# Transformer layer with causal rotary attention and a mixture of experts

A Trainium2 kernel in raw Bass, and a series of changes to it. Each change is traced through the code, then its result is given.

The kernel runs in phases, each an `nc.Block` in which every engine has its own instruction stream, ordered by semaphores. `project` goes over sixteen chunks of 512 tokens with one set of buffers per chunk parity `u`, and stores three-part bf16 queries and keys to `parts_dram` and values to `v_dram`. A flag, `bounded`, selects `attend`, which takes the exponential without a maximum, or `attend_unbounded`, which subtracts one; both write to `att_dram`, while the expert weights are loaded and split. `experts` then adds the output projection, normalises, routes and runs eight experts per chunk. PSUM is one eight-bank tensor shared out by bank number, and several semaphores start with `LEAD` = 2 credits so that the first rounds pass.

## The inputs

The reference program's inputs, by name, type and shape:

~~~text
L0_attn_x: float32 [4, 2048, 256]
L0_attn_Wq: float32 [256, 256]
L0_attn_Wk: float32 [256, 256]
L0_attn_Wv: float32 [256, 256]
L0_attn_Wo: float32 [256, 256]
L0_attn_bo: float32 [256]
L0_ffn_w1: float32 [8, 256, 128]
L0_ffn_b1: float32 [8, 128]
L0_ffn_w2: float32 [8, 128, 256]
L0_ffn_b2: float32 [8, 256]
L0_ffn_centroids: float32 [8, 256]
L0_ffn_w_route: float32 [8, 256]
~~~

## The kernel

This version passes the check below. Parts that the changes do not touch are left out, as marked.

~~~python
from contextlib import ExitStack
from types import SimpleNamespace
import concourse.bass as bass
from concourse import mybir
F32 = mybir.dt.float32
BF16 = mybir.dt.bfloat16
F32R = mybir.dt.float32r
I32 = mybir.dt.int32
ALU = mybir.AluOpType
ACT = mybir.ActivationFunctionType
AX = mybir.AxisListType
P = 128
B, N, D = 4, 2048, 256
H, HD = 16, 16
E, F = 8, 128
CH = 512
NC = N // CH
NCH = B * NC
TT = CH // P
KD = D // P
JH = 4
NG = H // JH
NKB = N // P
R = 6
QPART = (0, 0, 1, 1, 0, 2)
KPART = (0, 1, 0, 1, 2, 0)
PRODUCTS = ((0, 0), (0, 1), (1, 0))
SCORE_BOUND = 60.0
WEIGHT_BOUND = 1e6
LEAD = 2
def done(n):
    return n + 1 + LEAD
def two_before(n):
    return n - 1 + LEAD
def wait_alone(eng, semaphore, value, passed):
    eng.wait_ge(semaphore, value)
    eng.sem_inc(passed, 1)
def where(eng, flag, value):
    return eng.If(eng.value_load(flag[0:1, 0:1], min_val=0, max_val=1) == value)
def layer_kernel(nc, x, wqkv, wo, bo, w1, b1, w2, b2, lowest, cent, wr, cos, sin, tri, causal, head_mask, ident, out):
    ctx = ExitStack()
    with ctx:
        def sb(name, shape, dt=F32):
            return ctx.enter_context(nc.sbuf_tensor(name, shape, dt))
        def sem(name):
            return ctx.enter_context(nc.semaphore(name))
        parts_dram = nc.dram_tensor("parts_dram", (3, 2, B, D, N), BF16, kind="Internal").ap()
        v_dram = nc.dram_tensor("v_dram", (B, P, NG, NKB, JH * 2 * HD), F32, kind="Internal").ap()
        att_dram = nc.dram_tensor("att_dram", (NCH, D, CH), F32, kind="Internal").ap()
        bank = ctx.enter_context(nc.psum_tensor("bank", [P, 8, CH], F32))
# ... lines 51 to 63 left out
        with ExitStack() as s4:
            experts(nc, s4, x, weights, shared, ident_sb, bank, att_dram, out)
def load_const(nc, ctx, sb, sem, ident, ident_sb):
    loaded = sem("ident_loaded")
    with nc.Block() as block:
        @block.sync
        def _(sp):
            sp.dma_start(ident_sb[:], ident).then_inc(loaded, 16)
            sp.wait_ge(loaded, 16)
HEADS_WORDS = JH * N + NKB * JH * 2 * HD
def heads_buffers(sb, sem, u, memory=None):
    memory = memory or sb(f"b_heads{u}", [P, HEADS_WORDS])
    half = JH * N // 2
# ... lines 77 to 79 left out
LOADS = 2 * R + 1
def load_heads(sp, heads, parts_dram, v_dram, b, g):
    for to, picked, q in ((heads.q, QPART, 0), (heads.k, KPART, 1)):
        for r, part in enumerate(picked):
            sp.dma_start(to[r * HD:(r + 1) * HD, :, :],
                         parts_dram[part, q, bass.ds(b, 1), g * JH * HD:(g + 1) * JH * HD, :]
                         .rearrange("o (j d) t -> d (o j) t", d=HD)).then_inc(heads.loaded, 16)
    sp.dma_start(heads.v.rearrange("p k j r -> p (k j r)"),
                 v_dram[bass.ds(b, 1), :, g].rearrange("o p k r -> (o p) (k r)")).then_inc(heads.loaded, 16)
def project(nc, ctx, x, wqkv, cos, sin, head_mask, ident_sb, bank, parts_dram, v_dram, heads, bounded):
    def sb(name, shape, dt=F32):
        return ctx.enter_context(nc.sbuf_tensor(name, shape, dt))
    def sem(name):
        return ctx.enter_context(nc.semaphore(name))
    NT = 2 * KD
# ... lines 95 to 134 left out
    xn_ready = sem("a_xn_ready")
    xnT_summed = sem("a_xnT_summed")
    xnT_high_ready = sem("a_xnT_high_ready")
    xnT_ready = sem("a_xnT_ready")
    w_high_ready = sem("a_w_high_ready")
    w_ready = sem("a_w_ready")
    qk_summed = sem("a_qk_summed")
    v_summed = sem("a_v_summed")
    v_ready = sem("a_v_ready")
    q_step = sem("a_q_step")
    qk_read = [sem("a_q_read"), sem("a_k_read")]
    rope_step = sem("a_rope_step")
    rot_ready = [sem("a_q_rot_ready"), sem("a_k_rot_ready")]
    part0_ready = sem("a_part0_ready")
    rest_ready = sem("a_rest_ready")
    part1_ready = sem("a_part1_ready")
    part2_ready = sem("a_part2_ready")
    LN_STEPS, ROPE_STEPS = 2, 2
    def over_chunks(body, meanwhile=None):
        def run(eng):
            with eng.Fori(0, B - 1) as b:
                for c in range(NC):
                    body(eng, b, c, NC)
            for c in range(NC):
                body(eng, B - 1, c, NC - 1 - c)
                if c == 1 and meanwhile:
                    meanwhile(eng)
        return run
    def halves(b, c):
        return b * (NC // 2) + c // 2 + 1
    with nc.Block() as block:
        @block.sync
        def _(sp):
            def load_x(n, u):
                sp.dma_start(x_sb[u][:], x[bass.ds(n * CH, CH), :].rearrange("(t p) d -> p t d", p=P))\
                  .then_inc(x_loaded[u], 16)
            load_x(0, 0)
            sp.dma_start(w_in[:], wqkv.rearrange("(k p) n -> p k n", p=P)).then_inc(weights_loaded, 16)
            sp.dma_start(cos_sb[:], cos).then_inc(weights_loaded, 16)
            sp.dma_start(sin_sb[:], sin).then_inc(weights_loaded, 16)
            load_x(1, 1)
            sp.dma_start(head_sb[:], head_mask).then_inc(head_loaded, 16)
            sp.wait_ge(xn_ready, 1 + LEAD)
            load_x(2, 0)
            def preload(sp):
                for u in range(2):
                    sp.wait_ge(parts_stored[u], 16 * 6 * (NC // 2 + 1))
                    sp.wait_ge(v_stored[u], 16 * TT * (NC // 2 + 1))
                load_heads(sp, heads, parts_dram, v_dram, 0, 0)
            def body(sp, b, c, ahead):
                n, u = b * NC + c, c % 2
                if ahead >= 3:
                    wait_alone(sp, xn_ready, done(n) + 1, passed)
                    load_x(n + 3, 1 - u)
                wait_alone(sp, v_ready, done(n), passed)
                for t in range(TT):
                    sp.dma_start(v_dram[bass.ds(b, 1), :, :, c * TT + t, :].rearrange("o p g r -> p (o g) r"),
                                 v_sb[u][:, t].rearrange("p (g j) r -> p g (j r)", g=NG)).then_inc(v_stored[u], 16)
                for q in range(2):
                    wait_alone(sp, part2_ready, done(n) * 2 - 1 + q, passed)
                    for i in range(3):
                        sp.dma_start(parts_dram[i, q, bass.ds(b, 1), :, c * CH:(c + 1) * CH]
                                     .rearrange("o (k p) t -> p (o k) t", p=P),
                                     parts[u][:, i, KD * q:KD * (q + 1)]).then_inc(parts_stored[u], 16)
            over_chunks(body, preload)(sp)
            for u in range(2):
                sp.wait_ge(v_stored[u], 16 * TT * (NCH // 2 + 1))
                sp.wait_ge(parts_stored[u], 16 * 6 * (NCH // 2 + 1))
        @block.tensor
        def _(pe):
            def transposes(n, u):
                pe.wait_ge(xn_ready, done(n))
                pe.wait_ge(xnT_ready, done(n) - 1)
                for k in range(KD):
                    for t in range(TT):
                        mm = pe.transpose(bank[:, k, t * P:(t + 1) * P], xn[u][:, t, k * P:(k + 1) * P], ident_sb[:])
                mm.then_inc(xnT_summed, 1)
            pe.sem_inc(xnT_summed, LEAD)
            pe.wait_ge(weights_loaded, 48)
            for t in range(NT):
# ... lines 215 to 220 left out
            pe.wait_ge(gram_step, 1)
            def body(pe, b, c, ahead):
                n, u = b * NC + c, c % 2
                pe.wait_ge(xnT_ready, done(n))
# ... lines 225 to 249 left out
        def _(act):
# ... lines 251 to 264 left out
            def turned(n, u):
                act.wait_ge(xnT_summed, done(n))
                nc.scalar.copy(xnT[u][0][:], bank[:, 0:KD, :]).then_inc(xnT_high_ready, 1)
# ... lines 268 to 287 left out
            part(1, 0, 0, 0)
            def body(act, b, c, ahead):
                n, u = b * NC + c, c % 2
                if ahead >= 2:
# ... lines 292 to 309 left out
        def _(pool):
            nc.gpsimd.memset(eps[:], 1e-5).then_inc(consts_set, 1)
            pool.sem_inc(part2_ready, LEAD * 2)
            pool.sem_inc(rot_ready[1], 1)
            for u in range(2):
                nc.gpsimd.memset(v_sb[u][:, :, :, HD:2 * HD], 1.0).then_inc(consts_set, 1)
                pool.sem_inc(parts_stored[u], 16 * 6)
                pool.sem_inc(v_stored[u], 16 * TT)
            def rests(n, u, q):
                of = slice(KD * q, KD * (q + 1))
                pool.wait_ge(part0_ready, n * 2 + q + 1)
                nc.gpsimd.tensor_tensor(rest[:, of], rot[u][:, of], parts[u][:, 0, of],
                                        ALU.subtract).then_inc(rest_ready, 1)
            def last_part(n, u, q):
                of = slice(KD * q, KD * (q + 1))
                pool.wait_ge(part1_ready, n * 2 + q + 1)
                nc.gpsimd.tensor_tensor(parts[u][:, 2, of], rest[:, of], parts[u][:, 1, of],
                                        ALU.subtract).then_inc(part2_ready, 1)
            def beginning(n, u):
                rests(n, u, 0)
                pool.wait_ge(halves_ready, n + 2)
                nc.gpsimd.tensor_tensor(rot[u][:, KD:], cosed[1][:], swapped[1][:], ALU.add).then_inc(rot_ready[1], 1)
                last_part(n, u, 0)
            beginning(0, 0)
            def body(pool, b, c, ahead):
                n, u = b * NC + c, c % 2
                rests(n, u, 1)
                last_part(n, u, 1)
                if ahead >= 1:
                    beginning(n + 1, 1 - u)
            over_chunks(body)(pool)
        @block.vector
        def _(dve):
# ... lines 343 to 399 left out
            nc.vector.tensor_reduce(limits[:, 0:2], row_sums[:].rearrange("p (q k) -> p q k", q=2), AX.X, ALU.max)\
              .then_inc(gram_step, 1)
            def body(dve, b, c, ahead):
                n, u = b * NC + c, c % 2
                if ahead >= 2:
# ... lines 405 to 412 left out
                rotate(n, u, c, 1)
            over_chunks(body)(dve)
            dve.wait_ge(limits_turned, 1)
            nc.vector.tensor_reduce(largest[:], bank[0:1, 0, 0:3 * P].rearrange("p (j r) -> p j r", j=3), AX.X, ALU.max)\
              .then_inc(gram_step, 1)
            dve.wait_ge(gram_step, 5)
            nc.vector.tensor_tensor(within[:, 0:1], largest[:, 0:1], largest[:, 1:2], ALU.mult)
            nc.vector.tensor_scalar(within[:, 1:2], largest[:, 2:3], WEIGHT_BOUND, None, ALU.is_le).then_inc(gram_step, 1)
            dve.wait_ge(gram_step, 6)
            nc.vector.tensor_scalar(largest[:, 0:1], within[:, 0:1], (SCORE_BOUND * HD / D) ** 2, None, ALU.is_le)\
              .then_inc(gram_step, 1)
            dve.wait_ge(gram_step, 7)
            nc.vector.tensor_tensor(bounded[:], largest[:, 0:1], within[:, 1:2], ALU.mult).then_inc(gram_step, 1)
            dve.wait_ge(gram_step, 8)
def expert_weights(sb, sem):
    wo_in = sb("c_wo_in", [P, KD, D])
    w1_in = sb("c_w1_in", [P, KD, E, F])
    w2_in = sb("c_w2_in", [P, E, D])
    wo_sb = [sb(f"c_wo{i}", [P, KD, D], F32R) for i in range(2)]
    bo_sb = sb("c_bo", [P, TT, D])
    w1_sb = [sb(f"c_w1{i}", [P, KD, E, F], F32R) for i in range(2)]
    b1_sb = sb("c_b1", [P, E])
    w2_sb = [sb(f"c_w2{i}", [P, E, D], F32R) for i in range(2)]
    b2_in = sb("c_b2_in", [3 * E, D])
    lowest_sb = sb("c_lowest", [3 * E, 1])
    b2_high = sb("c_b2_high", [3 * E, D], F32R)
    b2_sb = sb("c_b2", [3 * E, D], F32R)
    cent_sb = sb("c_cent", [E, D])
    cent_sq = sb("c_cent_sq", [E, D])
    cent_n = sb("c_cent_n", [E, 1])
    cent_s = sb("c_cent_s", [E, 1])
    cent_half = sb("c_cent_half", [E, 1])
    wr_sb = sb("c_wr", [E, D])
    loaded = sem("c_weights_loaded")
    cent_loaded = sem("c_cent_loaded")
    cent_step = sem("c_cent_step")
    half_set = sem("c_cent_half_set")
    cent_rooted = sem("c_cent_rooted")
    high_ready = sem("c_weights_high_ready")
    low_ready = sem("c_weights_low_ready")
    def load(sp, tri_sb, tri, tri_loaded, wo, bo, w1, b1, w2, b2, lowest, cent, wr):
        sp.dma_start(cent_sb[:], cent).then_inc(cent_loaded, 16)
        sp.dma_start(tri_sb[:], tri).then_inc(tri_loaded, 16)
        transfers = [(wr_sb[:], wr), (wo_in[:], wo.rearrange("(k p) n -> p k n", p=P)),
                     (w1_in[:, 0], w1[:, 0:P, :].rearrange("e p f -> p e f")),
                     (w1_in[:, 1], w1[:, P:D, :].rearrange("e p f -> p e f")), (b1_sb[:], b1),
                     (w2_in[:], w2.rearrange("e f d -> f e d")), (lowest_sb[:], lowest)]
        transfers += [(b2_in[r * E:(r + 1) * E, :], b2) for r in range(3)]
        transfers += [(bo_sb[:, t], bo.partition_broadcast(P)) for t in range(TT)]
        for to, source in transfers:
            sp.dma_start(to, source).then_inc(loaded, 16)
        load.count = len(transfers)
    def prepare(nc, dve):
        dve.wait_ge(cent_loaded, 16)
        nc.vector.tensor_tensor(cent_sq[:], cent_sb[:], cent_sb[:], ALU.mult).then_inc(cent_step, 1)
        dve.wait_ge(cent_step, 1)
        nc.vector.tensor_reduce(cent_n[:], cent_sq[:], AX.X, ALU.add).then_inc(cent_step, 1)
        dve.wait_ge(loaded, 16 * load.count)
        nc.vector.tensor_copy(wo_sb[0][:], wo_in[:])
        nc.vector.tensor_copy(w1_sb[0][:], w1_in[:])
        nc.vector.tensor_copy(w2_sb[0][:], w2_in[:])
        nc.vector.tensor_copy(b2_high[:], b2_in[:]).then_inc(high_ready, 1)
        dve.wait_ge(high_ready, 1)
        nc.vector.tensor_tensor(wo_sb[1][:], wo_in[:], wo_sb[0][:].bitcast(F32), ALU.subtract)
        nc.vector.tensor_tensor(w1_sb[1][:], w1_in[:], w1_sb[0][:].bitcast(F32), ALU.subtract)
        nc.vector.tensor_tensor(w2_sb[1][:], w2_in[:], w2_sb[0][:].bitcast(F32), ALU.subtract)
        nc.vector.scalar_tensor_tensor(out=b2_sb[:], in0=b2_high[:].bitcast(F32), scalar=lowest_sb[:, 0:1], in1=b2_in[:],
                                       op0=ALU.mult, op1=ALU.add).then_inc(low_ready, 1)
        dve.wait_ge(cent_rooted, 1)
        nc.vector.tensor_scalar(cent_s[:], cent_s[:], 1e-12, None, ALU.max).then_inc(cent_rooted, 1)
        dve.wait_ge(cent_rooted, 2)
        nc.vector.reciprocal(cent_n[:], cent_s[:]).then_inc(cent_step, 1)
        dve.wait_ge(cent_step, 3)
        nc.vector.tensor_scalar(cent_sb[:], cent_sb[:], cent_n[:, 0:1], None, ALU.mult).then_inc(cent_step, 1)
    def root(nc, pool):
        nc.gpsimd.memset(cent_half[:], 0.5).then_inc(half_set, 1)
        pool.wait_ge(half_set, 1)
        pool.wait_ge(cent_step, 2)
        nc.gpsimd.tensor_tensor(cent_s[:], cent_n[:], cent_half[:], ALU.pow).then_inc(cent_rooted, 1)
    return SimpleNamespace(wo=wo_sb, bo=bo_sb, w1=w1_sb, b1=b1_sb, w2=w2_sb, b2=b2_sb, cent=cent_sb, wr=wr_sb,
                           load=load, prepare=prepare, root=root)
def attend(nc, ctx, tri, bounded, bank, parts_dram, v_dram, att_dram, heads, weights, weight_sources):
    def sb(name, shape, dt=F32):
        return ctx.enter_context(nc.sbuf_tensor(name, shape, dt))
    def sem(name):
        return ctx.enter_context(nc.semaphore(name))
    groups = [heads, heads_buffers(sb, sem, 1)]
    q_sb, k_sb, v_sb = [x.q for x in groups], [x.k for x in groups], [x.v for x in groups]
    tri_sb = sb("b_tri", [P, 2, P])
    PB = 8
    probs = [sb(f"b_probs{i}", [P, 2, CH]) for i in range(PB)]
# ... lines 504 to 506 left out
    passed = sem("b_passed")
    tri_loaded = sem("b_tri_loaded")
    qkv_loaded = [x.loaded for x in groups]
    scores_summed = sem("b_scores_summed")
    probs_ready = sem("b_probs_ready")
    probs_masked = sem("b_probs_masked")
    steps_summed = sem("b_steps_summed")
    o_copied = sem("b_o_copied")
    norm_step = sem("b_norm_step")
    o_ready = sem("b_o_ready")
    o_stored = [sem(f"b_o_stored{i}") for i in range(2)]
    steps = [(c, kb) for c in range(NC) for kb in range((c + 1) * TT)]
    GS = len(steps)
    body_steps = [(u, c, kb) for u in range(2) for c, kb in steps]
    SB = len(body_steps)
    on_diagonal = [kb >= c * TT for _, c, kb in body_steps]
    MB = 2 * sum(on_diagonal)
    last_of_chunk = [kb == (c + 1) * TT - 1 for _, c, kb in body_steps]
    def slot(m):
        return bank[:, 2 * (m % 3):2 * (m % 3) + 2, :]
    def first_column(c, kb):
        return max(0, kb - c * TT) * P
    with nc.Block() as block:
        @block.sync
        def _(sp):
            weights.load(sp, tri_sb, tri, tri_loaded, *weight_sources)
            with where(sp, bounded, 1):
                def stores(b, g):
                    for c in range(NC):
                        k = c % 2
                        wait_alone(sp, o_ready, done(b * NG * NC + g * NC + c), passed)
                        for j in range(JH):
                            row = (g * JH + j) * HD
                            sp.dma_start(att_dram[bass.ds(b * NC + c, 1), row:row + HD, :].rearrange("o d t -> (o d) t"),
                                         o_norm[k][j * 2 * HD:j * 2 * HD + HD, :]).then_inc(o_stored[k], 16)
                for u in range(2):
                    sp.sem_inc(o_stored[u], 16 * JH)
                load_heads(sp, groups[1], parts_dram, v_dram, 0, 1)
                def sequence(b, last):
                    for g in range(NG):
                        stores(b, g)
                        if g + 2 < NG or not last:
                            wait_alone(sp, steps_summed, (b * NG + g + 1) * GS, passed)
                            load_heads(sp, groups[g % 2], parts_dram, v_dram, b + (g + 2) // NG, (g + 2) % NG)
                with sp.Fori(0, B - 1) as b:
                    sequence(b, False)
                sequence(B - 1, True)
                for k in range(2):
                    sp.wait_ge(o_stored[k], 16 * JH * (B * NG * NC // 2 + 1))
        @block.tensor
        def _(pe):
            with where(pe, bounded, 1):
                with pe.Fori(0, B * NG // 2) as i:
                    def scores(m):
                        u, c, kb = body_steps[m // 2]
                        if m % (2 * GS) == 0:
                            pe.wait_ge(qkv_loaded[u], 16 * LOADS * (i + 1))
                        if m >= 3:
                            pe.wait_ge(probs_ready, i * 2 * SB + m - 2)
                        off = first_column(c, kb)
                        for h in range(2):
                            j = 2 * (m % 2) + h
                            mm = pe.matmul(slot(m)[:, h, off:CH], k_sb[u][:, j, kb * P:(kb + 1) * P],
                                           q_sb[u][:, j, c * CH + off:(c + 1) * CH], start=True, stop=True)
                        mm.then_inc(scores_summed, 1)
                    def outputs(n):
                        u, c, kb = body_steps[n]
                        if on_diagonal[n]:
                            pe.wait_ge(probs_masked, i * MB + 2 * sum(on_diagonal[:n + 1]))
                        else:
                            pe.wait_ge(probs_ready, i * 2 * SB + 2 * n + 2)
                        if kb == 0:
                            pe.wait_ge(o_copied, two_before(i * 2 * NC + u * NC + c))
                        off = first_column(c, kb)
                        for j in range(JH):
                            mm = pe.matmul(bank[2 * HD * j:2 * HD * (j + 1), 6 + c % 2, off:CH], v_sb[u][:, kb, j, :],
                                           probs[(2 * n + j // 2) % PB][:, j % 2, off:CH],
                                           start=(kb == 0), stop=last_of_chunk[n])
                        mm.then_inc(steps_summed, 1)
                    scores(0)
                    scores(1)
                    scores(2)
                    for n in range(SB):
                        if n + 1 < SB:
                            scores(2 * n + 3)
                        if n >= 1:
                            outputs(n - 1)
                        if n + 2 < SB:
                            scores(2 * n + 4)
                    outputs(SB - 1)
        @block.scalar
        def _(act):
            with where(act, bounded, 1):
                with act.Fori(0, B * NG // 2) as i:
                    for m in range(2 * SB):
                        u, c, kb = body_steps[m // 2]
                        act.wait_ge(scores_summed, i * 2 * SB + m + 1)
                        if m >= PB:
                            act.wait_ge(steps_summed, i * SB + (m - PB) // 2 + 1)
                        off = first_column(c, kb)
                        nc.scalar.activation(probs[m % PB][:, :, off:CH], slot(m)[:, :, off:CH], ACT.Exp,
                                             scale=1.0 / HD).then_inc(probs_ready, 1)
        @block.gpsimd
        def _(pool):
            weights.root(nc, pool)
            with where(pool, bounded, 1):
                pool.wait_ge(tri_loaded, 16)
                with pool.Fori(0, B * NG // 2) as i:
                    for m in range(2 * SB):
                        u, c, kb = body_steps[m // 2]
                        if on_diagonal[m // 2]:
                            off = first_column(c, kb)
                            pool.wait_ge(probs_ready, i * 2 * SB + m + 1)
                            nc.gpsimd.tensor_tensor(probs[m % PB][:, :, off:off + P], probs[m % PB][:, :, off:off + P],
                                                    tri_sb[:], ALU.mult).then_inc(probs_masked, 1)
        @block.vector
        def _(dve):
            weights.prepare(nc, dve)
            with where(dve, bounded, 1):
                dve.sem_inc(o_copied, LEAD)
                dve.sem_inc(o_ready, LEAD)
                with dve.Fori(0, B * NG // 2) as i:
                    for n in range(SB):
                        if not last_of_chunk[n]:
                            continue
                        u, c, _ = body_steps[n]
                        k, q = c % 2, u * NC + c
                        dve.wait_ge(steps_summed, i * SB + n + 1)
                        nc.vector.tensor_copy(o_sb[k][:], bank[:, 6 + k, :]).then_inc(o_copied, 1)
                        wait_alone(dve, o_copied, done(i * 2 * NC + q), passed)
                        nc.vector.stream_shuffle(sums[:], o_sb[k][:], [HD + r % HD for r in range(2 * HD)])\
                          .then_inc(norm_step, 1)
                        dve.wait_ge(norm_step, i * 4 * NC + 2 * q + 1)
                        nc.vector.reciprocal(sums[:], sums[:]).then_inc(norm_step, 1)
                        dve.wait_ge(norm_step, i * 4 * NC + 2 * q + 2)
                        dve.wait_ge(o_stored[k], 16 * JH * (i * NC + q // 2 + 1))
                        nc.vector.tensor_tensor(o_norm[k][:], o_sb[k][:], sums[:], ALU.mult).then_inc(o_ready, 1)
def attend_unbounded(nc, ctx, causal, bounded, ident_sb, bank, parts_dram, v_dram, att_dram):
    def sb(name, shape, dt=F32):
        return ctx.enter_context(nc.sbuf_tensor(name, shape, dt))
    def sem(name):
        return ctx.enter_context(nc.semaphore(name))
# ... lines 649 to 670 left out
    o_summed = sem("g_o_summed")
    o_copied = sem("g_o_copied")
    sums_beside = sem("g_sums_beside")
    inverted = sem("g_inverted")
    o_ready = sem("g_o_ready")
    o_stored = sem("g_o_stored")
    LOADS = 2 * R + 1
    GT = JH * NKB
    def over_tiles(eng, group, tile):
        with eng.Fori(0, B) as b:
            with eng.Fori(0, NG) as g:
                i = b * NG + g
                group(b, g, i)
# ... lines 684 to 689 left out
    with nc.Block() as block:
        @block.sync
        def _(sp):
            with where(sp, bounded, 0):
                sp.dma_start(causal_sb[:], causal).then_inc(causal_loaded, 16)
                sp.sem_inc(o_stored, 16)
                def load(b, g, i):
                    wait_alone(sp, o_stored, 16 * (i * GT + 1), passed)
                    for to, picked, q in ((q_sb, QPART, 0), (k_sb, KPART, 1)):
                        for r, part in enumerate(picked):
                            sp.dma_start(to[r * HD:(r + 1) * HD, :, :],
                                         parts_dram[part, q, bass.ds(b, 1), bass.ds(g * JH * HD, JH * HD), :]
                                         .rearrange("o (j d) t -> d (o j) t", d=HD)).then_inc(qkv_loaded, 16)
                    sp.dma_start(v_sb[:].rearrange("p k j r -> p (k j r)"),
                                 v_dram[bass.ds(b, 1), :, bass.ds(g, 1)].rearrange("o p e k r -> (o p e) (k r)"))\
                      .then_inc(qkv_loaded, 16)
                def store(b, g, j, c, s, n):
                    wait_alone(sp, o_ready, n + 1, passed)
                    sp.dma_start(att_dram[bass.ds(b * NC + c, 1), bass.ds(g * JH * HD + j * HD, HD), s * P:(s + 1) * P]
                                 .rearrange("o d t -> (o d) t"), o_norm[0:HD, :]).then_inc(o_stored, 16)
                over_tiles(sp, load, store)
                sp.wait_ge(o_stored, 16 * (B * NG * GT + 1))
        @block.tensor
        def _(pe):
            with where(pe, bounded, 0):
                def loaded(b, g, i):
                    wait_alone(pe, qkv_loaded, 16 * LOADS * (i + 1), passed)
                def tile(b, g, j, c, s, n):
                    for k in range(NC):
                        mm = pe.matmul(bank[:, k, :], q_sb[:, j, bass.ds(c * CH + s * P, P)],
                                       k_sb[:, j, k * CH:(k + 1) * CH], start=True, stop=True)
                    mm.then_inc(scores_summed, 1)
                    pe.wait_ge(probs_ready, n + 1)
                    for k in range(NKB):
                        mm = pe.transpose(bank[:, k // TT, k % TT * P:(k % TT + 1) * P], probs[:, k * P:(k + 1) * P],
                                          ident_sb[:])
                    mm.then_inc(probs_turned, 1)
                    pe.wait_ge(probsT_ready, n + 1)
                    for k in range(NKB):
                        mm = pe.matmul(bank[0:2 * HD, 4, 0:P], v_sb[:, k, j, :], probsT[:, k * P:(k + 1) * P],
                                       start=(k == 0), stop=(k == NKB - 1))
                    mm.then_inc(o_summed, 1)
                over_tiles(pe, loaded, tile)
        @block.scalar
        def _(act):
            with where(act, bounded, 0):
                def tile(b, g, j, c, s, n):
                    act.wait_ge(top_negated, n + 1)
                    nc.scalar.activation(probs[:], scores[:], ACT.Exp, bias=minus_top[:, 0:1]).then_inc(probs_ready, 1)
                    act.wait_ge(probs_turned, n + 1)
                    nc.scalar.copy(probsT[:].rearrange("p (k t) -> p k t", k=NC), bank[:, 0:NC, :])\
                      .then_inc(probsT_ready, 1)
                over_tiles(act, none, tile)
        @block.vector
        def _(dve):
            with where(dve, bounded, 0):
                dve.wait_ge(causal_loaded, 16)
                def tile(b, g, j, c, s, n):
                    wait_alone(dve, scores_summed, n + 1, passed)
                    nc.vector.scalar_tensor_tensor(
                        out=scores[:].rearrange("p (k t) -> p k t", k=NC), in0=bank[:, 0:NC, :], scalar=1.0 / HD,
                        in1=causal_sb[:, bass.ds(N - P - s * P - c * CH, N)].rearrange("p (k t) -> p k t", k=NC),
                        op0=ALU.mult, op1=ALU.add).then_inc(scores_masked, 1)
                    dve.wait_ge(scores_masked, n + 1)
                    nc.vector.tensor_reduce(top[:], scores[:], AX.X, ALU.max).then_inc(top_found, 1)
                    dve.wait_ge(top_found, n + 1)
                    nc.vector.tensor_scalar(minus_top[:], top[:], -1.0, None, ALU.mult).then_inc(top_negated, 1)
                    dve.wait_ge(o_summed, n + 1)
                    nc.vector.tensor_copy(o_sb[:], bank[0:2 * HD, 4, 0:P]).then_inc(o_copied, 1)
                    wait_alone(dve, o_copied, n + 1, passed)
                    nc.vector.stream_shuffle(sums[:], o_sb[:], [HD + r % HD for r in range(2 * HD)])\
                      .then_inc(sums_beside, 1)
                    dve.wait_ge(sums_beside, n + 1)
                    nc.vector.reciprocal(sums[:], sums[:]).then_inc(inverted, 1)
                    dve.wait_ge(inverted, n + 1)
                    dve.wait_ge(o_stored, 16 * (n + 1))
                    nc.vector.tensor_tensor(o_norm[:], o_sb[:], sums[:], ALU.mult).then_inc(o_ready, 1)
                over_tiles(dve, none, tile)
def experts(nc, ctx, x, weights, shared, ident_sb, bank, att_dram, out):
    def sb(name, shape, dt=F32):
        return ctx.enter_context(nc.sbuf_tensor(name, shape, dt))
    def sem(name):
        return ctx.enter_context(nc.semaphore(name))
# ... lines 773 to 805 left out
    HB = 4
# ... lines 807 to 844 left out
    YB = (E + 1) * TT // 2
    EARLY, LATE = range(TT // 2), range(TT // 2, TT)
    LN_STEPS = 2
    GATE_STAGES = 10
    with nc.Block() as block:
        def over_chunks(body, apart=1):
            def run(eng):
                with eng.Fori(0, NCH // 2 - apart) as i:
                    for u in range(2):
# ... lines 854 to 858 left out
        def _(sp):
            def load(n, u):
                sp.dma_start(att_sb[u][:], att_dram[bass.ds(n, 1)].rearrange("o (k p) t -> p (o k) t", p=P))\
                  .then_inc(att_loaded[u], 16)
                sp.dma_start(x_sb[u][:], x[bass.ds(n * CH, CH), :].rearrange("(t p) d -> p t d", p=P))\
                  .then_inc(att_loaded[u], 16)
            load(0, 0)
            load(1, 1)
            sp.wait_ge(att_ready, 1)
            sp.wait_ge(x_added, 1)
            load(2, 0)
            def body(sp, i, u, n, ahead):
                if ahead >= 3:
                    sp.wait_ge(att_ready, n + 2)
                    wait_alone(sp, x_added, n + 2, passed)
                    load(n + 3, 1 - u)
                wait_alone(sp, y_added, done(n) * YB, passed)
                sp.dma_start(out[bass.ds(n * CH, CH), :].rearrange("(t p) d -> p t d", p=P), y[u][:])\
                  .then_inc(out_stored[u], 16)
            over_chunks(body, apart=2)(sp)
            for u in range(2):
                sp.wait_ge(out_stored[u], 16 * (NCH // 2 + 1))
        @block.tensor
        def _(pe):
            def projected(n, u, tiles):
                pe.wait_ge(att_ready, n + 1)
                for t in tiles:
                    for k in range(KD):
                        for i, (a, z) in enumerate(PRODUCTS):
                            mm = pe.matmul(bank[:, 2 + t // 2, (t % 2) * D:(t % 2 + 1) * D],
                                           att[u][a][:, k, t * P:(t + 1) * P], wo_sb[z][:, k, :],
                                           start=(k + i == 0), stop=(k == KD - 1 and i == 2))
                mm.then_inc(o_summed, 1)
            def turned(n, u):
                pe.wait_ge(xn_ready, done(n))
                pe.wait_ge(xnT_ready, done(n) - 1)
                for k in range(KD):
                    for t in range(TT):
                        mm = pe.transpose(bank[:, 4 + k, t * P:(t + 1) * P], xn[u][:, t, k * P:(k + 1) * P], ident_sb[:])
                mm.then_inc(xnT_summed, 1)
            def routed(n, u):
# ... lines 900 to 905 left out
            def scored_back(n):
                pe.wait_ge(scoresT_ready, n + 1)
                pe.transpose(bank[:, 2, P:2 * P], scoresT[:], ident_sb[:]).then_inc(scores_summed, 1)
            def first_product(n, u, e):
                pe.wait_ge(xnT_ready, done(n))
                pe.wait_ge(hid32_ready, n * E + e - 1 + LEAD * E)
                for k in range(KD):
                    for i, (a, z) in enumerate(PRODUCTS):
                        mm = pe.matmul(bank[:, e % 2, :], w1_sb[a][:, k, e, :], xnT[u][z][:, k, :],
                                       start=(k + i == 0), stop=(k == KD - 1 and i == 2))
                mm.then_inc(hid_summed, 1)
            def second_product(n, e):
                pe.wait_ge(hid_ready, n * E + e + 1)
                for t in range(TT):
                    m = e * TT // 2 + t // 2
                    if t % 2 == 0:
                        pe.wait_ge(y_added, n * YB + m - 1 + LEAD * YB)
                    for i, (a, z) in enumerate(PRODUCTS):
                        mm = pe.matmul(bank[:, 6 + m % 2, (t % 2) * D:(t % 2 + 1) * D],
# ... lines 925 to 927 left out
                        mm.then_inc(y_summed, 1)
            def turned_gates(n):
                pe.wait_ge(gate_halves_ready, n + 1)
                for t in range(TT):
                    mm = pe.transpose(bank[0:3 * E, 3, t * P:(t + 1) * P], gate_halves[:, t, :].bitcast(F32), ident_sb[:])
                mm.then_inc(gatesT_summed, 1)
            def last_bias(n):
                pe.wait_ge(gatesT_ready, n + 1)
                for t in range(TT):
                    m = E * TT // 2 + t // 2
                    if t % 2 == 0:
                        pe.wait_ge(y_added, n * YB + m - 1 + LEAD * YB)
                    mm = pe.matmul(bank[:, 6 + m % 2, (t % 2) * D:(t % 2 + 1) * D],
                                   gatesT[:, t * P:(t + 1) * P], b2_sb[:], start=True, stop=True)
                    if t % 2 == 1:
                        mm.then_inc(y_summed, 1)
            pe.sem_inc(xnT_summed, LEAD)
            for k in range(KD):
                pe.transpose(bank[:, 4, k * 2 * E:k * 2 * E + E], cent_sb[:, k * P:(k + 1) * P], ident_sb[0:E, 0:E])
                mm = pe.transpose(bank[:, 4, k * 2 * E + E:(k + 1) * 2 * E], wr_sb[:, k * P:(k + 1) * P], ident_sb[0:E, 0:E])
            mm.then_inc(routeT_summed, 1)
            for tiles in (LATE, EARLY):
                projected(0, 0, tiles)
            pe.wait_ge(route_ready, 2)
            turned(0, 0)
            pe.wait_ge(x2_ready, 1)
            for tiles in (LATE, EARLY):
                projected(1, 1, tiles)
            for e in range(E):
                first_product(0, 0, e)
            turned(1, 1)
            routed(0, 0)
            scored_back(0)
            def body(pe, i, u, n, ahead):
                for e in range(E):
                    second_product(n, e)
                    if e == E - 1 and ahead >= 2:
                        turned(n + 2, u)
                    if ahead >= 1:
                        first_product(n + 1, 1 - u, e)
                    if e == 0:
                        turned_gates(n)
                        if ahead >= 1:
                            routed(n + 1, 1 - u)
                    if e == 1 and ahead >= 1:
                        scored_back(n + 1)
                    if e == 2 and ahead >= 2:
                        pe.wait_ge(gatesT_ready, n + 1)
                        projected(n + 2, u, LATE)
                    if e == 3 and ahead >= 2:
                        pe.wait_ge(gate_step, (n + 1) * GATE_STAGES + 3)
                        projected(n + 2, u, EARLY)
                last_bias(n)
            over_chunks(body)(pe)
        @block.scalar
        def _(act):
            act.sem_inc(hid32_ready, LEAD * E)
            def att_highs(n, i, u):
                act.wait_ge(att_loaded[u], 32 * (i + 1))
                act.wait_ge(o_summed, 2 * (n - 1)) if not isinstance(n, int) or n >= 2 else None
                nc.scalar.copy(att[u][0][:], att_sb[u][:]).then_inc(att_high, 1)
            def turned(n, u):
# ... lines 990 to 998 left out
            def hidden(n, e):
# ... lines 1000 to 1002 left out
                nc.scalar.activation(hid32[e % HB][:], bank[:, e % 2, :], ACT.Gelu, bias=b1_sb[:, e:e + 1])\
                  .then_inc(hid32_ready, 1)
                act.wait_ge(hid32_ready, n * E + e + 1 + LEAD * E)
                nc.scalar.copy(hid[0][:, e, :], hid32[e % HB][:]).then_inc(hid_high, 1)
            att_highs(0, 0, 0)
# ... lines 1008 to 1013 left out
            exped(0)
            def body(act, i, u, n, ahead):
                for e in range(E):
                    if e == E - 1 and ahead >= 2:
# ... lines 1018 to 1031 left out
        def _(pool):
# ... lines 1033 to 1043 left out
            def x_and_bias(n, i, u):
                pool.wait_ge(att_loaded[u], 32 * (i + 1))
                if not isinstance(n, int) or n >= 2:
                    pool.wait_ge(y_added, (n - 2) * YB + 2 + LEAD * YB)
                nc.gpsimd.tensor_tensor(x2[u][:], x_sb[u][:], bo_sb[:], ALU.add).then_inc(x_added, 1)
            def low(n, e):
# ... lines 1050 to 1057 left out
            for e in range(E):
                low(0, e)
                if e == 1:
                    roots(1)
            def body(pool, i, u, n, ahead):
                for e in range(E):
                    if e == 5 and ahead >= 2:
# ... lines 1065 to 1073 left out
        def _(dve):
# ... lines 1075 to 1088 left out
            def norm(n, u, stage):
                if stage == 0:
                    dve.wait_ge(x_added, n + 1)
                    dve.wait_ge(o_summed, 2 * (n + 1))
                    nc.vector.tensor_tensor(x2[u][:], bank[:, 2:4, :].rearrange("p a (b d) -> p (a b) d", b=2), x2[u][:],
                                            ALU.add).then_inc(x2_ready, 1)
                if stage in (1, 2):
                    dve.wait_ge(x2_ready, n + 1)
                    for t in (EARLY, LATE)[stage - 1]:
                        ins = nc.vector.bn_stats(stats[:, t], x2[u][:, t])
                    if stage == 2:
                        ins.then_inc(ln_step, 1)
                if stage == 3:
# ... lines 1102 to 1106 left out
                    nc.vector.tensor_scalar(sq[:], mv[:, :, 1], float(D), None, ALU.mult)
                    nc.vector.tensor_scalar(var_eps[:], mv[:, :, 1], 1e-5, None, ALU.add).then_inc(var_ready, 1)
                if stage == 4:
                    dve.wait_ge(rstd_ready, 2 * (n + 1))
# ... lines 1111 to 1170 left out
            def add(n, i, u, m):
                e, a = m // 2, m % 2
                dve.wait_ge(y_summed, n * YB + m + 1)
                if m >= 2:
                    dve.wait_ge(y_added, n * YB + m - 1 + LEAD * YB)
                if e < E:
                    for t in (2 * a, 2 * a + 1):
# ... lines 1178 to 1197 left out
            norm_at = (8, 9, 10, 11, 12, 13)
            def body(dve, i, u, n, ahead):
                dve.wait_ge(gates_ready, n + 1)
                for m in range(YB):
# ... lines 1202 to 1209 left out
def kernel(**inputs):
# ... lines 1211 to 1234 left out
    aps = {k: nc.dram_tensor(k, a.shape, mybir.dt.from_np(a.dtype), kind="ExternalInput").ap() for k, a in arrays.items()}
    out = nc.dram_tensor("out", (B * N, D), F32, kind="ExternalOutput").ap()
# ... lines 1237 to 1240 left out
~~~

## The check

Each version is built for the chip and then run in the instruction-level simulator with its race detector on. The run must end, and the outputs must be finite and agree with the reference within bounds. A version can fail by a data race (a PSUM bank conflict among them), a semaphore race, a deadlock, NaN or inf, wrong values, a read of memory that it has not written, or a refusal by the build. The simulator fills memory that was never written with NaN and refuses most reads of bytes that still belong to an earlier tile.

## Change 1, to the kernel above

~~~diff
--- before.py
+++ after.py
@@ -150,15 +150,15 @@
     part1_ready = sem("a_part1_ready")
     part2_ready = sem("a_part2_ready")
     LN_STEPS, ROPE_STEPS = 2, 2
-    def over_chunks(body, meanwhile=None):
+    def over_chunks(body, between=None):
         def run(eng):
             with eng.Fori(0, B - 1) as b:
                 for c in range(NC):
                     body(eng, b, c, NC)
+            if between:
+                between(eng)
             for c in range(NC):
                 body(eng, B - 1, c, NC - 1 - c)
-                if c == 1 and meanwhile:
-                    meanwhile(eng)
         return run
     def halves(b, c):
         return b * (NC // 2) + c // 2 + 1
@@ -444,16 +444,13 @@
     cent_half = sb("c_cent_half", [E, 1])
     wr_sb = sb("c_wr", [E, D])
     loaded = sem("c_weights_loaded")
-    cent_loaded = sem("c_cent_loaded")
     cent_step = sem("c_cent_step")
     half_set = sem("c_cent_half_set")
     cent_rooted = sem("c_cent_rooted")
     high_ready = sem("c_weights_high_ready")
     low_ready = sem("c_weights_low_ready")
-    def load(sp, tri_sb, tri, tri_loaded, wo, bo, w1, b1, w2, b2, lowest, cent, wr):
-        sp.dma_start(cent_sb[:], cent).then_inc(cent_loaded, 16)
-        sp.dma_start(tri_sb[:], tri).then_inc(tri_loaded, 16)
-        transfers = [(wr_sb[:], wr), (wo_in[:], wo.rearrange("(k p) n -> p k n", p=P)),
+    def load(sp, wo, bo, w1, b1, w2, b2, lowest, cent, wr):
+        transfers = [(cent_sb[:], cent), (wr_sb[:], wr), (wo_in[:], wo.rearrange("(k p) n -> p k n", p=P)),
                      (w1_in[:, 0], w1[:, 0:P, :].rearrange("e p f -> p e f")),
                      (w1_in[:, 1], w1[:, P:D, :].rearrange("e p f -> p e f")), (b1_sb[:], b1),
                      (w2_in[:], w2.rearrange("e f d -> f e d")), (lowest_sb[:], lowest)]
@@ -463,7 +460,7 @@
             sp.dma_start(to, source).then_inc(loaded, 16)
         load.count = len(transfers)
     def prepare(nc, dve):
-        dve.wait_ge(cent_loaded, 16)
+        dve.wait_ge(loaded, 16 * load.count)
         nc.vector.tensor_tensor(cent_sq[:], cent_sb[:], cent_sb[:], ALU.mult).then_inc(cent_step, 1)
         dve.wait_ge(cent_step, 1)
         nc.vector.tensor_reduce(cent_n[:], cent_sq[:], AX.X, ALU.add).then_inc(cent_step, 1)
@@ -529,7 +526,8 @@
     with nc.Block() as block:
         @block.sync
         def _(sp):
-            weights.load(sp, tri_sb, tri, tri_loaded, *weight_sources)
+            sp.dma_start(tri_sb[:], tri).then_inc(tri_loaded, 16)
+            weights.load(sp, *weight_sources)
             with where(sp, bounded, 1):
                 def stores(b, g):
                     for c in range(NC):
~~~

The change moves `preload` from after the second chunk of the last batch to just before that batch, and counts the `cent_sb` transfer on `loaded` in place of `cent_loaded`. Two things are to be checked: whether batch 0's parts and values have all landed in `parts_dram` and `v_dram` before `load_heads` reads them, and whether the wait on `loaded` in `prepare` covers the `cent_sb` transfer.

Batch 0 is four chunks, two per `u`. A chunk makes six stores on `parts_stored[u]` and four on `v_stored[u]`, and Pool adds one chunk's worth to each in advance. `preload` waits for 16 * 6 * 3 = 288 and 16 * 4 * 3 = 192, the credit plus batch 0. SP now arrives with twelve chunks issued, so later stores also count. But chunk n + 2 refills the buffers that chunk n's stores read, and the race-checked kernel, whose writers are untouched, orders that refill behind those stores through these semaphores. SP waits on `v_ready` and `part2_ready` for chunks 4 and 5, hence batch 0 has landed. No awaited store is issued after `preload`, so SP cannot block itself. The destination `heads` is not a buffer that the chunks use, since the starting version already fills it while chunks 14 and 15 run.

`transfers` now has 8 + 3 + 4 = 15 entries, `(cent_sb[:], cent)` first, each adding 16 to `loaded`. SP's function sets `load.count` before `prepare` uses it. The wait for 240 equals every increment that `loaded` ever receives, so each transfer has posted all sixteen before the multiply reads `cent_sb`. `tri_sb` keeps its own `tri_loaded`.

Verdict: it passes the check.

Result: the version passed the check.

## Change 2, to the kernel above

~~~diff
--- before.py
+++ after.py
@@ -463,7 +463,7 @@
             sp.dma_start(to, source).then_inc(loaded, 16)
         load.count = len(transfers)
     def prepare(nc, dve):
-        dve.wait_ge(cent_loaded, 16)
+        dve.wait_ge(loaded, 16 * load.count)
         nc.vector.tensor_tensor(cent_sq[:], cent_sb[:], cent_sb[:], ALU.mult).then_inc(cent_step, 1)
         dve.wait_ge(cent_step, 1)
         nc.vector.tensor_reduce(cent_n[:], cent_sq[:], AX.X, ALU.add).then_inc(cent_step, 1)
~~~

The change makes the first wait in `prepare` a wait on `loaded` for `16 * load.count` in place of a wait on `cent_loaded` for 16. Two things are to be checked: whether `load.count` has its value when `prepare` is traced, and whether the `cent_sb` transfer is known to have landed before the multiply into `cent_sq` reads it.

SP's function calls `weights.load` and stands before the vector function that calls `prepare`, so `load.count` is set. `transfers` holds 7 + 3 + 4 = 14 entries, and the new wait asks for 224, everything that `loaded` receives.

The `cent_sb` transfer signals elsewhere: `sp.dma_start(cent_sb[:], cent).then_inc(cent_loaded, 16)`. It is issued first, with 8 partitions on eight engines; `wo_in`, with 128 partitions, uses all sixteen. The Trainium skill's page "DMA: Bandwidth & Descriptors" states that a semaphore increment lands only after every earlier write from that SDMA engine. So 224 on `loaded` leaves the centroids in place, and the multiply reads the right bytes.

What remains is `cent_loaded` itself. It is local to `expert_weights` and is not in the returned `SimpleNamespace`; the replaced line was its only wait. SP's transfer raises it to 16, no engine ever waits on it, and the program ends with those increments unawaited, a semaphore race under the check. These increments too precede those of `wo_in`, but the transfer uses only eight engines, so SP's sequencer writes the other 8 of the 16 itself, and no wait in this kernel orders an engine after all of them.

Verdict: it fails with a semaphore race.

Result: the version failed with a semaphore race.

~~~text
SemaphoreRace: The program ends on core 0 but no engine of the core is ordered after these semaphore increments. Wait for each on core 0 before the program ends (a plain Pool drain also waits for Pool's own DMAs):
  semaphore $140 c_cent_loaded: SP (I-1782) (incremented it to 16)
~~~

## Change 3, on top of change 1

~~~diff
--- before.py
+++ after.py
@@ -464,7 +464,6 @@
         nc.vector.tensor_tensor(cent_sq[:], cent_sb[:], cent_sb[:], ALU.mult).then_inc(cent_step, 1)
         dve.wait_ge(cent_step, 1)
         nc.vector.tensor_reduce(cent_n[:], cent_sq[:], AX.X, ALU.add).then_inc(cent_step, 1)
-        dve.wait_ge(loaded, 16 * load.count)
         nc.vector.tensor_copy(wo_sb[0][:], wo_in[:])
         nc.vector.tensor_copy(w1_sb[0][:], w1_in[:])
         nc.vector.tensor_copy(w2_sb[0][:], w2_in[:])
@@ -619,10 +618,10 @@
                                                     tri_sb[:], ALU.mult).then_inc(probs_masked, 1)
         @block.vector
         def _(dve):
+            dve.sem_inc(o_copied, LEAD)
+            dve.sem_inc(o_ready, LEAD)
             weights.prepare(nc, dve)
             with where(dve, bounded, 1):
-                dve.sem_inc(o_copied, LEAD)
-                dve.sem_inc(o_ready, LEAD)
                 with dve.Fori(0, B * NG // 2) as i:
                     for n in range(SB):
                         if not last_of_chunk[n]:
~~~

The change removes the second wait on `loaded` in `prepare` and moves the `LEAD` increments of `o_copied` and `o_ready` ahead of `prepare`, outside the branch on `bounded`. Two things are to be checked: whether the remaining wait on `loaded` covers every buffer that `prepare` reads, and whether `o_copied` and `o_ready` hold the counts their waiters expect for either value of `bounded`.

`prepare` reads six loaded buffers: `cent_sb`, `wo_in`, `w1_in`, `w2_in`, `b2_in` and `lowest_sb`. In the version it starts from, all six are among the 15 entries of `transfers`, each adding 16 to `loaded`. The first line of `prepare` waits for 16 * 15 = 240, the full total, before any vector instruction there. The removed wait asked for the same 240 later on the same queue. It ordered nothing else, since the first wait had already proved all 240, and the copies after it do not touch `cent_sq` or `cent_n`.

`two_before(0)` = 1 and `two_before(1)` = 2, so PE's first two chunks rest on `LEAD` alone, for banks 6 and 7, which hold no uncopied chunk. PE may now fill them while `prepare` runs, and `prepare` works only on SBUF tensors. The third chunk needs 3, which takes a real copy. `done(0)` = 3 on `o_copied` and on `o_ready` still needs one real increment beyond the two credits.

With `bounded` at 0, every waiter stands inside `where(..., bounded, 1)` and is skipped; `attend_unbounded` has its own `g_o_copied` and `g_o_ready`. Credits that nobody awaits are no fault by themselves: the passing kernel raises `passed` with `sem_inc`, and no printed line waits on it.

Verdict: it passes the check.

Result: the version passed the check.

## Change 4, to the kernel above

~~~diff
--- before.py
+++ after.py
@@ -621,10 +621,10 @@
                                                     tri_sb[:], ALU.mult).then_inc(probs_masked, 1)
         @block.vector
         def _(dve):
+            dve.sem_inc(o_copied, LEAD)
+            dve.sem_inc(o_ready, LEAD)
             weights.prepare(nc, dve)
             with where(dve, bounded, 1):
-                dve.sem_inc(o_copied, LEAD)
-                dve.sem_inc(o_ready, LEAD)
                 with dve.Fori(0, B * NG // 2) as i:
                     for n in range(SB):
                         if not last_of_chunk[n]:
~~~

The change moves the `LEAD` increments of `o_copied` and `o_ready` ahead of `weights.prepare`, outside the branch on `bounded`. Two things are to be checked: whether every wait on `o_copied` and `o_ready` in the bounded branch still counts the same completed work, and whether nothing depends on those two semaphores staying at zero when `bounded` is 0.

In the bounded branch each copy out of bank 6 or 7 adds 1 to `o_copied`, and each write of `o_norm[k]` adds 1 to `o_ready`, on top of `LEAD` = 2. PE waits for `two_before(n)` = n + 1: chunks 0 and 1 pass on the credit, and chunk 2 needs 3, so copy 0 must have emptied bank 6. DVE and SP wait for `done(n)` = n + 3, which is n + 1 real increments. The sums are the same wherever the credit is added. Only its time moves: PE can pass its first two waits while DVE is still in `prepare`, whose operands are all SBUF tensors, so banks 6 and 7 are PE's alone until `steps_summed` releases DVE's copy.

With `bounded` at 0 the two semaphores now end at 2. Their waits in the PE, SP and DVE functions all stand under `where(..., bounded, 1)`. `prepare` itself waits on `cent_loaded`, `cent_step`, `loaded`, `high_ready` and `cent_rooted`, and `attend_unbounded` creates `g_o_copied` and `g_o_ready`. Nothing consults the two credits there, and that alone is no fault: the passing kernel also raises `passed` with `sem_inc`, and no printed line waits on it.

Verdict: it passes the check.

Result: the version passed the check.

## Change 5, on top of change 1

~~~diff
--- before.py
+++ after.py
@@ -464,7 +464,6 @@
         nc.vector.tensor_tensor(cent_sq[:], cent_sb[:], cent_sb[:], ALU.mult).then_inc(cent_step, 1)
         dve.wait_ge(cent_step, 1)
         nc.vector.tensor_reduce(cent_n[:], cent_sq[:], AX.X, ALU.add).then_inc(cent_step, 1)
-        dve.wait_ge(loaded, 16 * load.count)
         nc.vector.tensor_copy(wo_sb[0][:], wo_in[:])
         nc.vector.tensor_copy(w1_sb[0][:], w1_in[:])
         nc.vector.tensor_copy(w2_sb[0][:], w2_in[:])
@@ -941,18 +940,18 @@
                         mm.then_inc(y_summed, 1)
             pe.sem_inc(xnT_summed, LEAD)
             for k in range(KD):
-                pe.transpose(bank[:, 4, k * 2 * E:k * 2 * E + E], cent_sb[:, k * P:(k + 1) * P], ident_sb[0:E, 0:E])
-                mm = pe.transpose(bank[:, 4, k * 2 * E + E:(k + 1) * 2 * E], wr_sb[:, k * P:(k + 1) * P], ident_sb[0:E, 0:E])
+                pe.transpose(bank[:, 2, k * 2 * E:k * 2 * E + E], cent_sb[:, k * P:(k + 1) * P], ident_sb[0:E, 0:E])
+                mm = pe.transpose(bank[:, 2, k * 2 * E + E:(k + 1) * 2 * E], wr_sb[:, k * P:(k + 1) * P], ident_sb[0:E, 0:E])
             mm.then_inc(routeT_summed, 1)
-            for tiles in (LATE, EARLY):
+            for tiles in (EARLY, LATE):
                 projected(0, 0, tiles)
             pe.wait_ge(route_ready, 2)
             turned(0, 0)
-            pe.wait_ge(x2_ready, 1)
-            for tiles in (LATE, EARLY):
-                projected(1, 1, tiles)
             for e in range(E):
                 first_product(0, 0, e)
+                if e == 1:
+                    for tiles in (EARLY, LATE):
+                        projected(1, 1, tiles)
             turned(1, 1)
             routed(0, 0)
             scored_back(0)
~~~

The change drops the second wait on `loaded`, puts the routing transposes in bank 2, runs `EARLY` before `LATE`, and moves `projected(1, 1, tiles)` between first products without its `x2_ready` wait. Two things are to be checked: whether the routing transposes are read from bank 2 before `projected(0, 0, EARLY)` writes there, and whether `norm` has read chunk 0's sums before `projected(1, 1, tiles)` overwrites them.

The routing transposes fill columns 0 to 31 and announce themselves on `routeT_summed`. In the version it starts from they go to bank 4, so whatever waits on that semaphore takes them from bank 4. Of this hand-over the diff changes only PE's side: the writer moves to bank 2 and the reader stays. No PE instruction of `experts` writes bank 4 before `turned(0, 0)`, which stands behind `pe.wait_ge(route_ready, 2)`. With `bounded` at 1, bank 4 then holds what the bounded attention left through `slot(m)` with m % 3 == 2: finite score values, ordered and not NaN.

A second fault is that `projected(0, 0, EARLY)` overwrites bank 2 with only a wait on `att_ready`. It is not the one met, because the reader never looks there.

`norm` stage 0 reads banks 2 and 3 before it raises `x2_ready`, and stages 1 and 2 wait for that. `turned(0, 0)` waits for `xn_ready` at 3 and transposes the normalised chunk, so PE is past that read at `projected(1, 1, tiles)`. The routing operands are set once, so tokens of every chunk are routed by attention scores.

Verdict: it gives wrong values.

Result: the version gave wrong values.

~~~text
output 0 (4, 2048, 256): relative error 6.633e-01 (under 2e-2 is asked for); farthest at (0, 1696, 55): -3.7256081104278564 for 0.9217747449874878
~~~
